# A change to a kernel

A Trainium2 kernel in Tile. Each change is traced through the code before it is run; then its result is given, and at the end why.

## The reference

~~~python
import numpy as np
import jax
import jax.numpy as jnp
def _softmax(x, axis=-1):
    return jax.nn.softmax(x, axis=axis)
def _gelu(x):
    return jax.nn.gelu(x, approximate=True)
def _silu(x):
    return jax.nn.silu(x)
def _sigmoid(x):
    return jax.nn.sigmoid(x)
def _layernorm(x, axis=-1, eps=1e-05):
    m = jnp.mean(x, axis=axis, keepdims=True)
    v = jnp.var(x, axis=axis, keepdims=True)
    return (x - m) / jnp.sqrt(v + eps)
def _scatter_add(tgt, idx, src, axis=0):
    return tgt.at[idx].add(src)
def _segment_sum(src, seg, n):
    return jax.ops.segment_sum(src, seg, n)
kernel_name = 'mk_cond_resid_d2_seqx_r4_6b2098'
def setup_inputs(seed: int=0):
    np.random.seed(seed)
    _w = jnp.asarray
    def _rec_inputs():
        import jax
        import jax.numpy as jnp
        _rk = jax.random.key(seed)
        x = -0.0003929 + 0.9999 * jax.random.normal(jax.random.fold_in(_rk, 1), (128, 64, 256), jnp.float32)
        _lenS = 64 - jax.random.randint(jax.random.fold_in(_rk, 7), (128,), 0, max(1, 64 // 4) + 1, jnp.int32)
        _lenS2 = 64 - jax.random.randint(jax.random.fold_in(_rk, 8), (128,), 0, max(1, 64 // 4) + 1, jnp.int32)
        itok_B_0_2 = jax.random.randint(jax.random.fold_in(_rk, 11), (128,), 0, 3, jnp.int32)
        condB_zX = jax.random.uniform(jax.random.fold_in(_rk, 12), (128,), jnp.float32, 0.0, 0.983423)
        condB_zY = jax.random.uniform(jax.random.fold_in(_rk, 13), (128,), jnp.float32, 0.0, 0.979075)
        condB_zR = jax.random.uniform(jax.random.fold_in(_rk, 14), (128,), jnp.float32, 0.0, 0.9968)
        return (x, itok_B_0_2, condB_zX, condB_zY, condB_zR)
    x, itok_B_0_2, condB_zX, condB_zY, condB_zR = _rec_inputs()
    def _L0_cond_setup():
        import jax, jax.numpy as jnp
        import numpy as np
        B, S, D, F, E = (8, 512, 256, 1024, 5)
        def _dense(x, wi_, wo_):
            return jax.nn.relu(x @ wi_) @ wo_
        key = jax.random.key(seed)
        ks = jax.random.split(key, 9)
        sc = 0.02
        return {'hidden_states': jax.random.normal(ks[0], (B, S, D), jnp.float32), 'type_label': jax.random.randint(ks[1], (B,), 0, E, jnp.int32), 'wi': jax.random.normal(ks[2], (E, D, F), jnp.float32) * sc, 'wo': jax.random.normal(ks[3], (E, F, D), jnp.float32) * sc, 'swi': jax.random.normal(ks[4], (2, D, F), jnp.float32) * sc, 'swo': jax.random.normal(ks[5], (2, F, D), jnp.float32) * sc, 'g1': jax.random.normal(ks[6], (3 * D, D), jnp.float32) * sc, 'g2': jax.random.normal(ks[7], (D, 3), jnp.float32) * sc}
    _L0_cond_all = _L0_cond_setup()
    _L0_cond_in = {k: v for k, v in _L0_cond_all.items() if k in ('wi', 'wo', 'swi', 'swo', 'g1', 'g2')}
    del _L0_cond_all
    def _L1_cond_setup():
        import jax, jax.numpy as jnp
        import numpy as np
        key = jax.random.key(seed)
        k1, k2, k3, k4 = jax.random.split(key, 4)
        B, H, W = (64, 256, 256)
        return {'y': jax.random.uniform(k1, (B, H, W), dtype=jnp.float32), 'zX': jax.random.uniform(k2, (B, 1), dtype=jnp.float32), 'zY': jax.random.uniform(k3, (B, 1), dtype=jnp.float32), 'zR': jax.random.uniform(k4, (B, 1), dtype=jnp.float32), 'dx': 1, 'dy': 1}
    _L1_cond_all = _L1_cond_setup()
    _L1_cond_in = {k: v for k, v in _L1_cond_all.items() if k in ()}
    del _L1_cond_all
    return {'x': x, 'itok_B_0_2': itok_B_0_2, 'condB_zX': condB_zX, 'condB_zY': condB_zY, 'condB_zR': condB_zR, 'L0_cond_wi': _L0_cond_in['wi'], 'L0_cond_wo': _L0_cond_in['wo'], 'L0_cond_swi': _L0_cond_in['swi'], 'L0_cond_swo': _L0_cond_in['swo'], 'L0_cond_g1': _L0_cond_in['g1'], 'L0_cond_g2': _L0_cond_in['g2']}
def reference(x, itok_B_0_2, condB_zX, condB_zY, condB_zR, L0_cond_wi, L0_cond_wo, L0_cond_swi, L0_cond_swo, L0_cond_g1, L0_cond_g2):
    import jax
    import jax.numpy as jnp
    def _L0_cond_ref(hidden_states, type_label, wi, wo, swi, swo, g1, g2):
        import jax, jax.numpy as jnp
        import numpy as np
        B, S, D, F, E = (8, 512, 256, 1024, 5)
        def _dense(x, wi_, wo_):
            return jax.nn.relu(x @ wi_) @ wo_
        x = hidden_states
        s0 = _dense(x, swi[0], swo[0])
        s1 = _dense(x, swi[1], swo[1])
        wi_sel = wi[type_label]
        wo_sel = wo[type_label]
        h = jax.nn.relu(jnp.einsum('bsd,bdf->bsf', x, wi_sel))
        eo = jnp.einsum('bsf,bfd->bsd', h, wo_sel)
        gate_in = jnp.concatenate([eo[:, 0], s0[:, 0], s1[:, 0]], axis=-1)
        w = jax.nn.softmax(jax.nn.relu(gate_in @ g1) @ g2, axis=-1)
        w = w[:, :, None, None]
        return eo * w[:, 0] + s0 * w[:, 1] + s1 * w[:, 2]
    def _L1_cond_ref(y, zX, zY, zR, dx, dy):
        import jax, jax.numpy as jnp
        import numpy as np
        yp_x = jnp.pad(y, ((0, 0), (0, 0), (1, 1)), mode='reflect')
        lap_x = (yp_x[:, :, :-2] - 2.0 * y + yp_x[:, :, 2:]) / (dx * dx)
        yp_y = jnp.pad(y, ((0, 0), (1, 1), (0, 0)), mode='reflect')
        lap_y = (yp_y[:, :-2, :] - 2.0 * y + yp_y[:, 2:, :]) / (dy * dy)
        du_dt = zX[:, :, None] * lap_x + zY[:, :, None] * lap_y + zR[:, :, None] * y * (1.0 - y)
        return du_dt
    x = x + _L0_cond_ref(x, itok_B_0_2, L0_cond_wi, L0_cond_wo, L0_cond_swi, L0_cond_swo, L0_cond_g1, L0_cond_g2)
    x = x + _L1_cond_ref(x, condB_zX[:, None], condB_zY[:, None], condB_zR[:, None], 1, 1)
    return x
_drawn_inputs = setup_inputs
def setup_inputs(seed=0):
    import zlib
    import numpy as np
    out = dict(_drawn_inputs(seed))
    spreads = {}
    factors = {'L0_cond_g1': 8.0, 'L0_cond_g2': 8.0}
    for name, (base, spread) in spreads.items():
        noise = np.random.default_rng([zlib.crc32(name.encode()), seed]).standard_normal(out[name].shape)
        drawn = base * np.exp(spread * noise) if base else spread * noise
        out[name] = jnp.asarray(drawn.astype(out[name].dtype))
    for name, factor in factors.items():
        out[name] = (out[name] * factor).astype(out[name].dtype)
    return out
~~~

## The kernel

This version passes the check below. Parts that the changes do not touch are left out, as marked.

~~~python
from contextlib import ExitStack
import concourse.bass as bass
import concourse.tile as tile
from concourse import mybir
from concourse._compat import with_exitstack
from concourse.masks import make_identity
F32 = mybir.dt.float32
F32R = mybir.dt.float32r
I32 = mybir.dt.int32
AF = mybir.ActivationFunctionType
ALU = mybir.AluOpType
AX = mybir.AxisListType
SP = mybir.EngineType.SP
P = 128
B, S, D, F = 128, 64, 256, 1024
NE = 5
NF = F // P
NQ = NF // 2
NB = 4
NU = B // NB + NE * (NB - 1) // NB
NSLOT = NU * NB
NQUAD = (B // NB - 3 * NE + 3) // 4
NPAIR = (B // NB - NE + 2) // 2
NBIG = NPAIR - 2 * NQUAD
NSURE = B // NB + 1 - 2 * NPAIR
HALF = NBIG - 1
UH = 2 * NPAIR + NSURE - 1
GROUPS = [(2 * NB * g, 2 * NB) for g in range(2 * NQUAD, NPAIR)] + [(u * NB, NB) for u in range(2 * NPAIR, UH)]
GROUPS.insert(HALF, (UH * NB, NB // 2))
NRUN = len(GROUPS)
GROUPS += [(u * NB, NB) for u in range(UH, NU)]
NG = len(GROUPS)
ST = 4
NT = S // ST
NP = NT // 2
N = ST * B
LAG = 2
EI = 100
NWARM = 8
# ... lines 40 to 42 left out
def cond_resid_kernel(ctx: ExitStack, tc: tile.TileContext, xg, xs, xn, itok, z, we, ws, g1, g2, out):
    nc = tc.nc
    const = ctx.enter_context(tc.tile_pool(name="const", bufs=1))
    wpool = ctx.enter_context(tc.tile_pool(name="wpool", bufs=8))
    win = ctx.enter_context(tc.tile_pool(name="win", bufs=2))
    pool4 = ctx.enter_context(tc.tile_pool(name="pool4", bufs=25))
    small = ctx.enter_context(tc.tile_pool(name="small", bufs=16))
    opool = ctx.enter_context(tc.tile_pool(name="opool", bufs=4))
    ppool = ctx.enter_context(tc.tile_pool(name="ppool", bufs=6, space=bass.MemoryType.PSUM))
    pseed = ctx.enter_context(tc.tile_pool(name="pseed", bufs=2, space=bass.MemoryType.PSUM))
    dram = ctx.enter_context(tc.tile_pool(name="dram", bufs=1, space=bass.MemoryType.DRAM))
    eo_d = dram.tile([NSLOT * NT, ST * D], F32, name="eo_d")
    sh_d = dram.tile([4, P, ST * D], F32, name="sh_d")
    wo_d = [dram.tile([P, 2 * 2 * D], F32, name=f"wo_d{i}") for i in range(2 * NQ)]
    wi_d = [dram.tile([P, 2, 7, P], F32, name=f"wi_d{i}") for i in range(2 * NQ)]
    def psum(name):
        return ppool.tile([P, 512], F32, tag="ps", name=name)
    def seeded(name):
        return pseed.tile([P, 512], F32, tag="pb", name=name)
    def slot4(name, dtype=F32R):
        return pool4.tile([P, 2, 512], dtype, tag="t4", name=name)
    def slot2(name, dtype=F32):
        return small.tile([P, 512], dtype, tag="s2", name=name)
    def mm(out_ap, lhsT, rhs, start, stop):
        tc.keep_in_program_order(
            nc.tensor.matmul(out_ap, lhsT=lhsT, rhs=rhs, start=start, stop=stop, skip_group_check=True)
        )
    class Ordered:
        on = False
        def __init__(self, engine):
            self.engine = engine
        def __getattr__(self, name):
            call = getattr(self.engine, name)
            def keep(*args, **kwargs):
                ins = call(*args, **kwargs)
                return tc.keep_in_program_order(ins) if Ordered.on else ins
            return keep
    vec, act, gps = (Ordered(engine) for engine in (nc.vector, nc.scalar, nc.gpsimd))
    def in_order(on):
        Ordered.on = on
    def dma(dst, src):
        tc.keep_in_program_order(nc.sync.dma_start(dst, src))
    def split(dst_hi, dst_lo, src, lo_eng):
        act.activation(dst_hi, src, AF.Copy)
        lo_eng.tensor_tensor(dst_lo, src, dst_hi.bitcast(F32), ALU.subtract)
    wsr, wop, wip = {}, {}, {}
    def load_ws(u, c0=0, c1=512):
        if u not in wsr:
            wsr[u] = slot4(f"wsr{u}", F32)
        e, q = divmod(u, NQ)
        dma(wsr[u][:, :, c0:c1], ws[e, :, 2 * q : 2 * q + 2, c0:c1])
    def slotw(name, shape, dtype):
        return wpool.tile(shape, dtype, tag="wo", name=name)
    def load_raw(u, src):
        wsr[u] = slotw(f"wsr{u}", [P, 2, 512], F32)
        dma(wsr[u], src)
    def split_wo(u):
        wop[u] = slotw(f"wo{u}", [P, 2, 2, D], F32R)
        split(wop[u][:, :, 0, :], wop[u][:, :, 1, :], wsr[u][:, :, 256:512], vec)
    def flat_wo(u):
        return wop[u].rearrange("p a b c -> p (a b c)").bitcast(F32)
    def keep_wo(u):
        dma(wo_d[u], flat_wo(u))
    def load_wo(u):
        wop[u] = slotw(f"wo{u}", [P, 2, 2, D], F32R)
        dma(flat_wo(u), wo_d[u])
    wsum = {}
    def sum_wi(u, eng):
        r = wsr[u]
        s = wsum[u] = slot2(f"wsum{u}")
        s1, s2, s3, s4 = (s[:, i * P : (i + 1) * P] for i in range(4))
        a11, a12, a21, a22 = (r[:, i, j * P : (j + 1) * P] for i in range(2) for j in range(2))
        eng.tensor_tensor(s1, a21, a22, ALU.add)
        eng.tensor_tensor(s2, s1, a11, ALU.subtract)
        eng.tensor_tensor(s3, a11, a21, ALU.subtract)
        eng.tensor_tensor(s4, a12, s2, ALU.subtract)
    def split_wi(u, parts=(0, 1)):
        r = wsr[u]
        if 0 in parts:
            wip[u] = win.tile([P, 2, 7, P], F32R, tag="w", name=f"wi{u}")
        w, a22 = wip[u], r[:, 1, P : 2 * P]
        blocks = ((A11, A22, r[:, 0, 0:256]), (A22, S1, a22)), ((S1, S4 + 1, wsum[u]),)
        for part in parts:
            for b0, b1, src in blocks[part]:
                dst = w[:, :, b0:b1, :].rearrange("p h b c -> p h (b c)")
                split(dst[:, 0, :], dst[:, 1, :], src, vec)
    def keep_wi(u):
        dma(wi_d[u], wip[u].bitcast(F32))
    def load_wi(n, q):
        u = (n % 2) * NQ + q
        w = win.tile([P, 2, 7, P], F32R, tag="w", name=f"wi{n}_{q}")
        dma(w.bitcast(F32), wi_d[u])
        wip[n * NQ + q] = w
    xraw, xop, xsum = {}, {}, {}
    def load_x(p, order=((0, 0), (1, 0), (0, 1), (1, 1))):
        for k, l in order:
            xraw[p, k, l] = slot2(f"xr{p}_{k}{l}")
            dma(xraw[p, k, l], xs[2 * p + l, :, k, :])
    def by_batch(ap):
        return ap.rearrange("p (j s) -> p j s", s=S)
    def sum_x(p, i, eng):
        b11, b12, b21, b22 = (xraw[p, k, l] for k in range(2) for l in range(2))
        like = by_batch if p >= EI else (lambda ap: ap)
        x = xsum[p, i] = slot2(f"xt{p}_{i}")
        a, b = {
            T1: lambda: (b12, b11),
            T2: lambda: (b22, like(xsum[p, T1])),
            T3: lambda: (b22, b12),
            T4: lambda: (b21, like(xsum[p, T2])),
        }[i]()
        eng.tensor_tensor(like(x), a, b, ALU.subtract)
    def split_x(p, i, eng):
        src = {B11: (0, 0), B21: (1, 0), B22: (1, 1)}
        src = xraw[(p,) + src[i]] if i in src else xsum[p, i]
        x = xop[p, i] = slot4(f"x{p}_{i}")
        like = by_batch if p >= EI and i in (B11, B21, B22) else (lambda ap: ap)
        split(like(x[:, 0, :]), like(x[:, 1, :]), src, eng)
    def behind(first, dst, load):
        gps.tensor_copy(dst[..., 0:1], first[..., 0:1])
        load()
    def load_ws_behind(first, u, c0, c1):
        if u not in wsr:
            wsr[u] = slot4(f"wsr{u}", F32)
        behind(first, wsr[u][:, 0, c0:c1], lambda: load_ws(u, c0, c1))
# ... lines 167 to 179 left out
    idle = small.tile([P, 512], mybir.dt.bfloat16, tag="s2", name="idle")
# ... lines 181 to 185 left out
    it_i = const.tile([P, 1], I32, name="it_i")
    nc.gpsimd.dma_start(it_i, itok)
    zt = const.tile([P, 3], F32, name="zt")
    g1t = opool.tile([P, ST + 2, D], F32, tag="yb", name="g1t")
    g2t = const.tile([P, 2, 3], F32, name="g2t")
    ident = const.tile([P, P], F32, name="ident")
    tab = const.tile([1, NSLOT + NU + 1], I32, name="tab")
    gidx = const.tile([P, NT], I32, name="gidx")
    gone = const.tile([P, 1], I32, name="gone")
    def order_batches():
        make_identity(nc, ident)
        tri = const.tile([P, P], F32, name="tri")
# ... lines 198 to 201 left out
        ones = const.tile([P, P], F32, name="ones")
        gps.memset(ones, 1.0)
        tables = slot2("below"), slot2("part")
        below, part = (t[:, 0 : 16 * NE * NE].rearrange("p (a b) -> p a b", b=4 * NE) for t in tables)
# ... lines 206 to 210 left out
        io_i = const.tile([P, NSLOT], I32, name="io_i")
        gps.iota(io_i, pattern=[[1, NSLOT]], base=0, channel_multiplier=0)
        io = const.tile([P, NSLOT], F32, name="io")
        vec.tensor_copy(io, io_i)
        bc_i = const.tile([P, 1], I32, name="bc_i")
        gps.iota(bc_i, pattern=[[0, 1]], base=0, channel_multiplier=1)
        bc = const.tile([P, 1], F32, name="bc")
        vec.tensor_copy(bc, bc_i)
        it = const.tile([P, 1], F32, name="it")
        vec.tensor_copy(it, it_i)
        vec.tensor_scalar(it, it, 0.0, float(NE - 1), ALU.max, ALU.min)
        oh = const.tile([P, NE], F32, name="oh")
# ... lines 223 to 227 left out
        rank = const.tile([P, NE], F32, name="rank")
        vec.tensor_copy(rank, pm[:, 0:NE])
        cnt = const.tile([P, NE], I32, name="cnt")
        vec.tensor_scalar(cnt, pm[:, NE : 2 * NE], float(NB - 1), None, ALU.add)
        cntb = const.tile([P, NE], I32, name="cntb")
        vec.tensor_scalar(cntb, cnt, -NB, None, ALU.bitwise_and)
        size = const.tile([P, 4, NE], F32, name="size")
        upto = const.tile([P, 4, NE], F32, name="upto")
# ... lines 236 to 248 left out
        base = const.tile([P, 4 * NE + 1], F32, name="base")
        vec.memset(base[:, 0:1], 0.0)
        vec.tensor_reduce(base[:, 1:], part, AX.X, ALU.add)
        shift = const.tile([P, 4, NE], F32, name="shift")
# ... lines 253 to 257 left out
        inside = const.tile([P, 3, NE], F32, name="inside")
# ... lines 259 to 263 left out
        slot = const.tile([P, 1], F32, name="slot")
        vec.tensor_reduce(slot, rank, AX.X, ALU.add)
        gf = const.tile([P, NT], F32, name="gf")
        slot16 = const.tile([P, 1], F32, name="slot16")
# ... lines 268 to 271 left out
        own = const.tile([P, NSLOT], F32, name="own")
# ... lines 273 to 276 left out
        ge = [const.tile([1, NU], F32, name=f"ge{i}") for i in range(4)]
        gt = const.tile([1, NU], F32, name="gt")
# ... lines 279 to 298 left out
    def clear_spare():
        zero = pool4.tile([P, ST * D], F32, tag="t4", name="zero")
        gps.memset(zero, 0.0)
        r0, r1 = UH * NB * NT, NSLOT * NT
        for r in range(r0, r1, P):
            n = min(P, r1 - r)
            dma(eo_d[r : r + n, :], zero[:n, :])
    graw, gw, gxr, gx, gval = {}, {}, {}, {}, {}
    spare = {}
    def own(g, key, make):
        if g < NRUN:
            return make()
        if key not in spare:
            spare[key] = make()
        return spare[key]
    def group_tile(g, shape, dtype, name):
        pool, tag = (pool4, "t4") if GROUPS[g][1] > NB else (small, "s2")
        return own(g, name, lambda: pool.tile(shape, dtype, tag=tag, name=f"{name}{g}"))
    def load_batches(s0, n, dst):
        for j0 in range(0, n, NB):
            _, vals = nc.values_load_multi_w_load_instructions(
                tab[0:1, s0 + j0 : s0 + j0 + NB], engines=(SP,), min_val=0, max_val=B - 1,
                skip_runtime_bounds_check_because="the table's entries are bounded on the chip",
            )
            for j in range(min(NB, n)):
                dma(dst(j0 + j), xg[bass.ds(vals[j], 1), :, :].rearrange("o p k -> p (o k)"))
    def load_group_x(g):
        s0, n = GROUPS[g]
        xr = gxr[g] = group_tile(g, [P, n, 2 * S], F32, "gxr")
        load_batches(s0, n, lambda j: xr[:, j, :])
    def expert_of(slot):
        u = slot // NB
        return nc.values_load(
            tab[0:1, NSLOT + u : NSLOT + u + 1], engines=(SP,), min_val=0, max_val=NE - 1,
            skip_runtime_bounds_check_because="the table's entries are bounded on the chip",
        )
    def group_expert(g):
        gval[g] = expert_of(GROUPS[g][0])
    def load_fours(n):
        s0 = (n - EI) * 4 * NB
        gval[n] = expert_of(s0)
        if n == EI:
            load_we(n, 0)
        xr = [opool.tile([P, ST + 2, D], F32, tag="yb", name=f"xr{n}_{l}") for l in range(2)]
        xr = [t.rearrange("p r d -> p (r d)")[:, 0 : 4 * S * NB].rearrange("p (j c) -> p j c", c=2 * S) for t in xr]
        load_batches(s0, 4 * NB, lambda j: xr[j // (2 * NB)][:, j % (2 * NB), :])
        for k in range(2):
            for l in range(2):
                xraw[n, k, l] = xr[l][:, :, k * S : (k + 1) * S]
    def load_we(n, q):
        load_raw(n * NQ + q, we[bass.ds(gval[n], 1), :, 2 * q : 2 * q + 2, :].rearrange("o p f c -> p (o f) c"))
    def load_group_w(g):
        group_expert(g)
        for h in range(NQ):
            r = own(g, ("raw", h), lambda: slot4(f"gwr{g}_{h}", F32))
            dma(r, we[bass.ds(gval[g], 1), :, 2 * h : 2 * h + 2, :].rearrange("o p f c -> p (o f) c"))
            graw[g, 2 * h], graw[g, 2 * h + 1] = r[:, 0, :], r[:, 1, :]
    def load_group(g):
        load_group_w(g)
        load_group_x(g)
    def load_first_group():
        load_group_x(0)
        group_expert(0)
        for f in range(NF):
            graw[0, f] = slot2(f"gwr0_{f}")
            dma(graw[0, f], we[bass.ds(gval[0], 1), :, f, :].rearrange("o p c -> p (o c)"))
    def split_group_x(g):
        hi = group_tile(g, [P, 2, GROUPS[g][1], S], F32R, "gxh")
        lo = group_tile(g, [P, 2, GROUPS[g][1], S], F32R, "gxl")
        src = gxr.pop(g).rearrange("p j (k s) -> p k j s", k=2)
        act.activation(hi, src, AF.Copy)
        gps.tensor_tensor(lo, src, hi.bitcast(F32), ALU.subtract)
        gx[g] = (hi.rearrange("p k j s -> p k (j s)"), lo.rearrange("p k j s -> p k (j s)"))
    def split_group_w(g, f):
        w = own(g, ("w", f), lambda: slot4(f"gw{g}_{f}"))
        split(w[:, 0, :], w[:, 1, :], graw[g, f], vec)
        gw[g, f] = w
    eot, yb, sh = {}, {}, {}
    wgt = const.tile([P, 3], F32, name="wgt")
    cz = const.tile([P, 3], F32, name="cz")
    gate_in = {}
    def gather(dst, src, idx):
        nc.gpsimd.indirect_dma_start(
            out=dst, out_offset=None, in_=src, in_offset=bass.IndirectOffsetOnAxis(ap=idx, axis=0)
        )
    def load_eo(t):
        eot[t] = pool4.tile([P, ST * D], F32, tag="t4", name=f"eo{t}")
        gather(eot[t], eo_d[:, :], gidx[:, t : t + 1])
    def load_y(t):
        yb[t] = opool.tile([P, ST + 2, D], F32, tag="yb", name=f"yb{t}")
        dma(yb[t][:, 2:, :], xn[:, t * ST : (t + 1) * ST, :])
    def load_gate():
        eog = small.tile([P, D], F32, tag="s2", name="eog")
        gather(eog, eo_d.rearrange("r (s d) -> (r s) d", d=D)[:, :], gone)
        gate_in["eo"] = eog
    def load_sh(t):
        for j in range(2):
            sh[t, j] = pool4.tile([P, ST, D], F32, tag="t4", name=f"sh{t}_{j}")
            dma(sh[t, j].rearrange("p s d -> p (s d)"), sh_d[2 * t + j])
    def load_row():
        row = gate_in["row"] = small.tile([P, 2, D], F32, tag="s2", name="row")
        for j in range(2):
            dma(row[:, j, :], sh_d[j, :, 0:D])
    def gate_shared():
        g = gate_in["s"] = small.tile([P, 4, P], F32, tag="s2", name="gis")
        pt = psum("pt_s")
        for i in range(4):
            tc.keep_in_program_order(
                nc.tensor.transpose(
                    pt[:, i * P : (i + 1) * P], gate_in["row"][:, i // 2, (i % 2) * P : (i % 2 + 1) * P], ident
                )
            )
        vec.tensor_copy(g.rearrange("p i c -> p (i c)"), pt)
    def gate_expert():
        g = gate_in["e"] = small.tile([P, 2, P], F32, tag="s2", name="gie")
        pt = psum("pt_e")
        for i in range(2):
            tc.keep_in_program_order(
                nc.tensor.transpose(pt[:, i * P : (i + 1) * P], gate_in["eo"][:, i * P : (i + 1) * P], ident)
            )
        vec.tensor_copy(g.rearrange("p i c -> p (i c)"), pt[:, 0 : 2 * P])
    def gate_hidden(src, blocks, name):
        ph = psum(name)
        for m in range(2):
            for i, block in enumerate(blocks):
                rhs = gate_in[src][:, i, :]
                mm(ph[:, m * P : (m + 1) * P], g1t[:, block, m * P : (m + 1) * P], rhs, i == 0, i == len(blocks) - 1)
        return ph[:, 0 : 2 * P]
    def gate_hidden_s():
        gate_in["hs"] = small.tile([P, 2 * P], F32, tag="s2", name="ghs")
        vec.tensor_copy(gate_in["hs"], gate_hidden("s", range(2, 6), "pgs"))
    def gate_hidden_e():
        gh = gate_in["h"] = small.tile([P, 2, P], F32, tag="s2", name="gh")
        flat = gh.rearrange("p m c -> p (m c)")
        vec.tensor_tensor(flat, gate_hidden("e", range(2), "pge"), gate_in["hs"], ALU.add)
        vec.tensor_scalar(flat, flat, 0.0, None, ALU.max)
    def gate_weights():
# ... lines 436 to 438 left out
        nmx = const.tile([P, 1], F32, name="nmx")
        lg = const.tile([P, 3], F32, name="lg")
# ... lines 441 to 444 left out
        sm = const.tile([P, 1], F32, name="sm")
# ... lines 446 to 448 left out
    def step_factors():
        vec.tensor_add(cz[:, 0:1], zt[:, 0:1], zt[:, 1:2])
        vec.tensor_scalar(cz[:, 0:1], cz[:, 0:1], -2.0, 1.0, ALU.mult, ALU.add)
        vec.tensor_add(cz[:, 0:1], cz[:, 0:1], zt[:, 2:3])
        vec.tensor_scalar(cz[:, 1:2], zt[:, 2:3], -1.0, None, ALU.mult)
        vec.tensor_scalar(cz[:, 2:3], zt[:, 1:2], 2.0, None, ALU.mult)
    def add_y(t, src, j, rows):
        y = yb[t][:, 2 + rows[0] : 2 + rows[-1] + 1, :]
        vec.scalar_tensor_tensor(y, src, wgt[:, j : j + 1], y, ALU.mult, ALU.add)
    def start_y(t, half):
        e = eot[t].rearrange("p (s d) -> p s d", d=D)
        add_y(t, e[:, 2 * half : 2 * half + 2, :], 0, (2 * half, 2 * half + 1))
    def halo(t):
        if t == 0:
            act.activation(yb[0][:, 1:2, :], yb[0][:, 3:4, :], AF.Copy)
        else:
            act.activation(yb[t][:, 0:2, :], yb[t - 1][:, ST : ST + 2, :], AF.Copy)
    dif = {}
    def half_rows(t, half):
        if t == 0:
            return (2, 2) if half == 0 else (4, 1)
        if t == NT - 1:
            return (1, 2) if half == 0 else (3, 1)
        return (1 + 2 * half, 2)
    def edges(dst, c, eng):
        if eng is act:
            act.activation(dst[..., 0 : D : D - 1], c[..., 1 : D - 1 : D - 3], AF.Copy, scale=2.0)
        else:
            eng.tensor_scalar(dst[..., 0 : D : D - 1], c[..., 1 : D - 1 : D - 3], 2.0, None, ALU.mult)
    def diffuse_a(t, half, eng=gps, edge=gps):
        y = yb[t]
        r0, n = half_rows(t, half)
        c = y[:, r0 : r0 + n, :]
        a, b, q = (small.tile([P, 2, D], F32, tag="s2", name=f"l{k}{t}_{r0}") for k in "abq")
        dif[t, half] = a[:, :n, :], b[:, :n, :], q[:, :n, :], c
        act.activation(q[:, :n, :], c, AF.Identity, bias=cz[:, 0:1], scale=cz[:, 1:2])
        eng.tensor_tensor(a[:, :n, 1 : D - 1], c[:, :, 0 : D - 2], c[:, :, 2:D], ALU.add)
        edges(a[:, :n, :], c, edge)
        eng.tensor_tensor(b[:, :n, :], y[:, r0 - 1 : r0 - 1 + n, :], y[:, r0 + 1 : r0 + 1 + n, :], ALU.add)
    def diffuse_b(t, half, step):
        a, b, q, c = dif[t, half]
        if step == 0:
            vec.tensor_mul(q, q, c)
        elif step == 1:
            vec.scalar_tensor_tensor(q, a, zt[:, 0:1], q, ALU.mult, ALU.add)
        else:
            vec.scalar_tensor_tensor(q, b, zt[:, 1:2], q, ALU.mult, ALU.add)
            diffuse_end(t, half)
    def diffuse_end(t, half):
        a, b, q, c = dif.pop((t, half))
        r0, n = half_rows(t, half)
        s0 = ST * t + r0 - 2
        dma(out[:, s0 : s0 + n, :], q)
    ha, hb, accs, late = {}, {}, {}, []
    def tokens(n):
        return n if n >= EI else n // 2
    def product(dst, w, i, x, start, stop):
        for j, (wp, xp) in enumerate(((0, 0), (0, 1), (1, 0))):
            mm(dst, w[:, wp, i, :], x[:, xp, :], start and j == 0, stop and j == 2)
    def hidden(store, key, src):
        h = slot4(f"h{key[0]}_{key[1]}{'ab'[store is hb]}")
        act.activation(h[:, 0, :], src, AF.Relu)
        vec.scalar_tensor_tensor(h[:, 1, :], src, 0.0, h[:, 0, :].bitcast(F32), ALU.max, ALU.subtract)
        store[key] = h
    def run(work):
        for w in work:
            w()
    def finish_late():
        run(late)
        late.clear()
    def unit(n, q, gaps, hooks):
# ... lines 520 to 522 left out
        pa = psum(f"pa{n}_{q}")
        pb = seeded(f"pb{n}_{q}")
        product(pa, w, A11, xop[p, B11], True, False)
        act.activation(pb, pa, AF.Copy)
        finish_late()
        run(gaps[0])
        run(hooks[0])
        product(pb, w, S2, xop[p, T2], False, False)
        product(pa, w, A12, xop[p, B21], False, True)
        u2 = slot2(f"u2_{n}_{q}")
        act.activation(u2, pb, AF.Copy)
        hidden(ha, (n, f), pa)
        run(gaps[1])
        run(hooks[1])
        product(pb, w, S3, xop[p, T3], False, False)
        pd = psum(f"pd{n}_{q}")
        product(pd, w, S1, xop[p, T1], True, False)
        u3 = slot2(f"u3_{n}_{q}")
        act.activation(u3, pb, AF.Copy)
        c22 = slot2(f"c22_{n}_{q}")
        vec.tensor_tensor(c22, pd, u3, ALU.add)
        run(gaps[2])
        run(hooks[2])
        product(pb, w, A22, xop[p, T4], False, True)
        product(pd, w, S4, xop[p, B22], False, True)
        hidden(hb, (n, f + 1), c22)
        hidden(ha, (n, f + 1), pb)
        vec.tensor_tensor(pd, pd, u2, ALU.add)
        late.append(lambda: hidden(hb, (n, f), pd))
        run(hooks[3])
    def plain_weights(u, raw):
        w = slot4(f"wi_plain{u}").rearrange("p h c -> p (h c)").rearrange("p (h f c) -> p h f c", h=2, f=2)
        split(w[:, 0, :, :], w[:, 1, :, :], raw[:, :, 0:256], vec)
        return w
    def plain_tile(n, q, l, w, x, bank, apart=False):
        ps = [bank(f"pu{n}_{q}{l}{f}") for f in range(2)]
        todo = [(k, j, wp, xp) for k in range(2) for j, (wp, xp) in enumerate(((0, 0), (0, 1), (1, 0)))]
        order = [(f, *t) for f in range(2) for t in todo] if apart else [(f, *t) for t in todo for f in range(2)]
        for f, k, j, wp, xp in order:
            mm(ps[f], w[:, wp, f, k * P : (k + 1) * P], x[k][:, xp, :], k + j == 0, k == 1 and j == 2)
        return [lambda f=f: hidden((ha, hb)[l], (n, 2 * q + f), ps[f]) for f in range(2)]
    def plain_units():
        x12 = slot4("x12")
        w = []
        def weights(u):
            w.append(plain_weights(u, wsr[u]))
        def tile(u, l, bank=psum):
            return plain_tile(0, u, l, w[u], (xop[0, B11], xop[0, B21]) if l == 0 else (x12, xop[0, B22]), bank)
        split_x(0, B11, vec)
        weights(0)
# ... lines 573 to 582 left out
        sum_wi(2, gps)
        wide, narrow = tile_a(0, 0)
        run(tile(1, 0))
        run(wide)
# ... lines 587 to 597 left out
    def row_work(n, l, i, fs, wide):
        store = (ha, hb)[l]
        u0 = n * NQ if n >= EI else n % 2 * NQ
        def one(f):
            key = n, l, i
            if key not in accs:
                accs[key] = ppool.tile([P, 2, D], F32, tag="ps", name=f"acc{n}_{l}{i}")
# ... lines 605 to 611 left out
            else:
                mm(accs[key][:, 0, :], h[:, 1, cols], wo[:, 0, :], False, f == NF - 1)
                if f == NF - 1:
                    evacuate(n, l, i)
        return [lambda f=f: one(f) for f in fs]
    def tile_a(n, q):
        fs = (2 * q, 2 * q + 1)
        if n == 2 * NP - 1:
            return [[w for f in fs for i in range(ST) for w in row_work(n, 0, i, (f,), wide)] for wide in (True, False)]
        return [[w for i in range(ST) for w in row_work(n, 0, i, fs, wide)] for wide in (True, False)]
    def tile_b(n, rows, fs=range(NF)):
        return [[w for i in rows for w in row_work(n, 1, i, fs, wide)] for wide in (True, False)]
    def evacuate(n, l, i):
        acc = accs.pop((n, l, i))
        if n >= EI:
            o = small.tile([P, D], F32, tag="s2", name=f"eo{n}_{l}{i}")
            act.activation(o, acc[:, 0, :], AF.Copy)
            vec.tensor_add(o, acc[:, 1, :], o)
            r0 = ((n - EI) * 4 * NB + l * 2 * NB) * S + i * P
            dma(eo_d.rearrange("r (s d) -> (r s) d", d=D)[r0 : r0 + P, :], o)
        elif n < 2:
            if i == 0:
                sh[l, n] = pool4.tile([P, ST, D], F32, tag="t4", name=f"sh{l}_{n}")
# ... lines 635 to 637 left out
            if i == ST - 1:
                dma(sh_d[2 * l + n], sh.pop((l, n)).rearrange("p s d -> p (s d)"))
        else:
            t = n // 2 * 2 + l
            for half in (0,) if n == 2 * NP - 1 else (1, 0):
                add_y(t, acc[:, half, :], 1 + n % 2, (i, i))
    def item(n, before, bg):
        last, first = n == 2 * NP - 1, n == 0
        for q in range(NQ):
            hooks = [bg.get((q, j), []) for j in range(4)]
            if first and q < 2:
                gaps = None
            elif q == 0:
                wide, narrow = before
                gaps = [wide[: len(wide) // 2], wide[len(wide) // 2 :], narrow]
            else:
                wide, narrow = tile_a(n, q - 1)
                gaps = [wide[:5], wide[5:], narrow]
            if first and q == 0:
                plain_units()
            elif last and q == NQ - 1:
                end_unit(n, gaps, hooks)
            elif not first or q > 1:
                unit(n, q, gaps, hooks)
        if last:
            return None
        wide, narrow = tile_a(n, NQ - 1)
        run(row_work(n, 1, 0, range(NF - 2), True))
        finish_late()
        run(wide)
        run(narrow)
        run(bg.get((NQ, 0), []))
        rest = row_work(n, 1, 0, (NF - 2, NF - 1), True)
        w1, _ = tile_b(n, (1,))
        run(rest + w1 + tile_b(n, (0, 1))[1])
        run(bg.get((NQ, 1), []))
        return tile_b(n, (2, 3))
    last_raw, last_op = {}, {}
    def load_last(n):
        q, p = NQ - 1, n // 2
        last_raw["w"] = slot4("w_last", F32)
        dma(last_raw["w"][:, :, 0:256], ws[n % 2, :, 2 * q : 2 * q + 2, 0:256])
        last_raw["x"] = slot2("x_last")
        dma(last_raw["x"], xs[2 * p + 1, :, 0, :])
    def split_last_w(n):
        last_op["w"] = plain_weights("_last", last_raw["w"])
    def split_last_x(n):
        x = last_op["x"] = slot4("x12_last")
        split(x[:, 0, :], x[:, 1, :], last_raw["x"], vec)
    def diagonals():
        d = slot2("diag")
        last_op["d"] = [d[:, i * P : (i + 1) * P] for i in range(3)]
        for dst, f in zip(last_op["d"], (zt[:, 0:1], zt[:, 1:2], cz[:, 2:3])):
            act.activation(dst, ident, AF.Copy, scale=f)
    def end_unit(n, gaps, hooks):
# ... lines 693 to 696 left out
        run(out_a)
        for g in gaps:
            run(g)
        for h in hooks:
            run(h)
        for i in range(ST):
            for wide in (True, False):
                run(row_work(n, 0, i, (2 * q, 2 * q + 1), wide))
        diffuse_a(t - 1, 0, vec, act)
        out_b = plain_tile(n, q, 1, w, (last_op["x"], xop[p, B22]), psum, True)
# ... lines 707 to 726 left out
        qb, qc = (small.tile([P, D], F32, tag="s2", name=f"end_q{k}") for k in "bc")
        lb, lc = (psum(f"lin_{k}")[:, 0:D] for k in "bc")
        def beside(dst, row, stop=False):
            mm(dst[:, 1:D], dx, row[:, 0 : D - 1], False, False)
            mm(dst[:, 0 : D - 1], dx, row[:, 1:D], False, False)
            mm(dst[:, 0 : D : D - 1], dx, row[:, 1 : D - 1 : D - 3], False, stop)
# ... lines 733 to 746 left out
        diffuse_b(t, 1, 2)
        vec.tensor_tensor(qc, lc, qc, ALU.add)
        nc.scalar.dma_start(out[:, S - 1, :], qc)
        vec.tensor_tensor(qb, lb, qb, ALU.add)
        nc.sync.dma_start(out[:, S - 2, :], qb)
    hbuf, gacc, total = {}, {}, []
    def up(g, f):
        w, (xh, xl), cols = gw[g, f], gx[g], GROUPS[g][1] * S
        ps = own(g, ("up", f % 2), lambda: (seeded if f % 2 and cols == 512 else psum)(f"up{g}_{f}"))
        todo = [(k, wp, xx) for k in range(2) for wp, xx in ((0, xh), (0, xl), (1, xh))]
        for i, (k, wp, xx) in enumerate(todo):
            mm(ps[:, :cols], w[:, wp, k * P : (k + 1) * P], xx[:, k, :], i == 0, i == len(todo) - 1)
        hi = own(g, ("h", f), lambda: slot2(f"gh{g}_{f}", F32R))
        lo = slot2(f"gl{g}_{f}", F32R) if cols == 512 else hi[:, 256:512]
        act.activation(hi[:, :cols], ps[:, :cols], AF.Relu)
        vec.scalar_tensor_tensor(
            lo[:, :cols], ps[:, :cols], 0.0, hi[:, :cols].bitcast(F32), ALU.max, ALU.subtract
        )
        hbuf[g, f] = hi, lo
    def down(g, fs):
        w = [gw.pop((g, f)) for f in fs]
        m = GROUPS[g][1] * S // P
        h = [hbuf.pop((g, f)) for f in fs]
        if fs[0] == 0:
            gacc[g] = [
                own(g, ("acc", i), lambda: ppool.tile([P, 2, D], F32, tag="ps", name=f"gacc{g}_{i}")) for i in range(m)
            ]
        for i in range(m):
            for j, f in enumerate(fs):
                mm(gacc[g][i], h[j][0][:, i * P : (i + 1) * P], w[j][:, :, 256:512], f == 0, False)
        for i in range(m):
            for j, f in enumerate(fs):
                mm(gacc[g][i][:, 0, :], h[j][1][:, i * P : (i + 1) * P], w[j][:, 0, 256:512], False, f == NF - 1)
            if fs[-1] == NF - 1 and g != NRUN - 1:
                store_group(g, i)
    def store_group(g, i):
        acc = gacc[g][i]
        o = own(g, ("o", i), lambda: small.tile([P, D], F32, tag="s2", name=f"ge{g}_{i}"))
        act.activation(o, acc[:, 0, :], AF.Copy)
        vec.tensor_add(o, acc[:, 1, :], o)
        r0 = GROUPS[g][0] * S + i * P
        dma(eo_d.rearrange("r (s d) -> (r s) d", d=D)[r0 : r0 + P, :], o)
    def ahead(g, f):
        if g >= NRUN:
            return
        if f == 0:
            if g == NRUN - 3:
                slots = nc.values_load(
                    tab[0:1, NSLOT + NU : NSLOT + NU + 1], min_val=0, max_val=NSLOT,
                    skip_runtime_bounds_check_because="the table's entries are bounded on the chip",
                )
                total.append(slots)
            if g + 1 < NRUN:
                if g <= NBIG and g != HALF:
                    load_group_w(g + 1)
                if g != HALF:
                    load_group_x(g + 1)
            if g < 2:
                reload(g)
            for u in range(3 * g, min(3 * g + 3, 2 * NQ)):
                load_wo(u)
            if g == NRUN - 2:
                load_x(1)
            if g == NRUN - 1:
                load_wi(2, 0)
                load_wi(2, 1)
                load_row()
        if f == 5 and g < 2:
            again(g)
        if g + 1 == HALF and f == 4:
            load_group_x(g + 2)
        if f == 6 and (g + 1 == HALF or NBIG <= g < NRUN - 2):
            load_group_w(g + 2)
        if g == 0 and f + FIRST < NF:
            split_group_w(0, f + FIRST)
        if g == HALF + 1 and f + 6 < NF:
            split_group_w(g, f + 6)
        if g + 1 < NRUN:
            if f == (0 if g == HALF else 4):
                split_group_x(g + 1)
            if g != HALF or f < 6:
                split_group_w(g + 1, f)
        elif f < 7:
            if f < 4:
                sum_x(1, T1 + f, gps)
            split_x(1, (B11, B21, T2, T3, T1, T4, B22)[f], vec)
    def stream(g0, g1):
        steps = [(g, tuple(range(f, f + LAG))) for g in range(g0, g1) for f in range(0, NF, LAG)]
        for i in range(len(steps) + 1):
            if i < len(steps):
                for f in steps[i][1]:
                    ahead(steps[i][0], f)
                    up(steps[i][0], f)
            if i >= 1:
                down(*steps[i - 1])
    def join(*parts):
        bg = {}
        for part in parts:
            for k, v in part.items():
                bg.setdefault(k, []).extend(v)
        return bg
    def at(k, *work):
        return {divmod(k, 4): list(work)}
    FIRST = 4
    def out_parts(u):
        split_wo(u)
        if u < 2 * NQ:
            keep_wo(u)
    def in_parts(u, parts):
        split_wi(u, parts)
        if 1 in parts and u < 2 * NQ:
            keep_wi(u)
    UNITS = list(range(2 * NQ)) + list(range(EI * NQ, (EI + NQUAD) * NQ))
    def load_unit(u):
        if u in wsr:
            return
        if u < 2 * NQ:
            load_ws(u)
        else:
            load_we(*divmod(u, NQ))
    def weights_of(n, first=0):
        parts = []
        for q in range(first, NQ):
            v = UNITS.index(n * NQ + q)
            own, *behind = UNITS[v : v + 4]
            if len(behind) > 0:
                parts.append(at(4 * q, lambda u=behind[0]: in_parts(u, (0,))))
                parts.append(at(4 * q + 1, lambda u=behind[0]: in_parts(u, (1,))))
            parts.append(at(4 * q + 2, lambda u=own: out_parts(u)))
            if len(behind) > 1:
                parts.append(at(4 * q + 3, lambda u=behind[1]: sum_wi(u, vec)))
            if len(behind) > 2:
                parts.append(at(4 * q + 3, lambda u=behind[2]: load_unit(u)))
        return join(*parts)
    def reload(u):
        e, q = divmod(u, NQ)
        load_raw(u, ws[e, :, 2 * q : 2 * q + 2, :])
    def again(u):
        sum_wi(u, gps)
        split_wi(u)
        keep_wi(u)
        wip.pop(u)
    ordering = order_batches()
    def order():
        next(ordering, None)
    bg = join(
        at(8, lambda: split_x(0, T1, vec), lambda: split_x(0, T4, vec), lambda: sum_wi(3, vec), lambda: load_ws(4)),
        weights_of(0, 2),
        at(14, order),
        at(16, order),
        at(17, order),
    )
    left = item(0, ([], []), bg)
    def next_fours(n, sums, splits):
        return join(
            *(at(k, lambda i=i: sum_x(n, i, vec)) for i, k in zip((T1, T2, T3, T4), sums)),
            *(
                at(k, lambda i=i: split_x(n, i, gps if i == B22 else vec))
                for i, k in zip((B11, T2, B21, T3, T1, T4, B22), splits)
            ),
        )
    bg = join(
        weights_of(1),
        at(2, order),
        at(3, lambda: load_fours(EI)),
        at(8, lambda: dma(zt, z)),
        at(11, clear_spare, lambda: dma(g1t, g1), lambda: dma(g2t, g2)),
        next_fours(EI, (10, 12, 14, 15), (15, 16, 16, 16, 16, 17, 17)),
    )
    left = item(1, left, bg)
    for n in range(EI, EI + NQUAD):
        parts = [weights_of(n)]
        if n + 1 < EI + NQUAD:
            parts += [
                at(0, lambda: load_fours(n + 1)),
                next_fours(n + 1, (6, 10, 14, 15), (15, 16, 16, 16, 16, 17, 17)),
            ]
        else:
            parts += [
                at(12, load_first_group),
                at(16, lambda: split_group_x(0), *(lambda f=f: split_group_w(0, f) for f in range(FIRST))),
            ]
        left = item(n, left, join(*parts))
    wide, narrow = left
    run(wide + narrow)
    in_order(False)
    stream(0, NRUN)
    tc.mark_branch_hint_location("seldom", "LikelyTaken", (mybir.EngineType.PE,))
    with tc.If(total[0] > UH * NB, label="seldom"):
        for g in range(NRUN, NG):
            load_group(g)
            split_group_x(g)
            for f in range(NF):
                split_group_w(g, f)
            stream(g, g + 1)
    in_order(True)
    for i in range(len(gacc[NRUN - 1])):
        store_group(NRUN - 1, i)
    def ahead_w(n):
        return {
            (q, 3): [lambda m=n + (q + 2) // NQ, r=(q + 2) % NQ: load_wi(m, r)]
            for q in range(NQ)
            if n * NQ + q + 2 < 2 * NP * NQ - 1
        }
    def next_x(p):
        if p == NP:
            return {}
        if p == 2:
            sums, splits, eng, slow = (8, 9, 10, 11), (12, 15, 14, 16, 16, 17, 16), gps, (B11, B21, B22)
        else:
            sums, splits, eng, slow = (10, 12, 14, 15), (15, 16, 16, 16, 16, 17, 17), vec, (B22,)
        return join(
            at(4, lambda: load_x(p)),
            *(at(k, lambda i=i: sum_x(p, i, eng)) for i, k in zip((T1, T2, T3, T4), sums)),
            *(
                at(k, lambda i=i: split_x(p, i, gps if i in slow else vec))
                for i, k in zip((B11, T2, B21, T3, T1, T4, B22), splits)
            ),
        )
    def diffusion(t, k, with_halo=True, second=3, steps=(0, 1, 2)):
        parts = [at(k, lambda: halo(t))] if with_halo else []
        for half in range(2):
            i = k + second * half
            parts.append(at(i, lambda half=half: diffuse_a(t, half)))
            for step in range(3):
                parts.append(at(i + 2 + steps[step] * half + step * (1 - half), lambda half=half, step=step: diffuse_b(t, half, step)))
        return join(*parts)
    def starts(t, k, apart=1):
        return join(*(at(k + apart * half, lambda half=half: start_y(t, half)) for half in range(2)))
    def sums(t, k):
        work = []
        for j in range(2):
            for half in range(2):
                rows = 2 * half, 2 * half + 1
                work.append(
                    lambda j=j, rows=rows: add_y(t, sh[t, j][:, rows[0] : rows[1] + 1, :], 1 + j, rows)
                )
        work += [lambda half=half: start_y(t, half) for half in range(2)]
        return join(*(at(k + i, w) for i, w in enumerate(work)))
    left = [], []
    for p in range(1, NP):
        ta, tb = 2 * p, 2 * p + 1
        for e in range(2):
            n = 2 * p + e
            parts = [ahead_w(n)]
            if n == 2:
                load_gate()
                parts.append(at(0, gate_shared))
                parts.append(at(1, gate_hidden_s))
                parts.append(at(4, lambda: load_y(0)))
                parts.append(at(5, step_factors))
                parts.append(at(4, gate_expert))
                parts.append(at(6, gate_hidden_e, lambda: load_y(2)))
                parts.append(at(7, lambda: load_sh(0)))
# ... lines 1001 to 1040 left out
def kernel(x, itok_B_0_2, condB_zX, condB_zY, condB_zR, L0_cond_wi, L0_cond_wo, L0_cond_swi, L0_cond_swo, L0_cond_g1, L0_cond_g2):
# ... lines 1042 to 1045 left out
    def weights(wi, wo):
        wi, wo = np.asarray(wi), np.asarray(wo)
        e = wi.shape[0]
        a = wi.reshape(e, 2, P, NF, P).transpose(0, 2, 3, 1, 4).reshape(e, P, NF, 2 * P)
        b = wo.reshape(e, NF, P, D).transpose(0, 2, 1, 3)
        return np.ascontiguousarray(np.concatenate([a, b], axis=-1))
# ... lines 1052 to 1063 left out
    args = [
        nc.dram_tensor(f"{n}_in", a.shape, mybir.dt.from_np(a.dtype), kind="ExternalInput").ap()
        for n, a in arrays.items()
    ]
    args.append(nc.dram_tensor("y_out", (B, S, D), F32, kind="ExternalOutput").ap())
# ... lines 1069 to 1073 left out
~~~

## The check

Each version is built for the chip and then run in the instruction-level simulator with its race detector on. The run must end, and the outputs must be finite and agree with the reference within bounds. A version can fail by a data race, a semaphore race, a deadlock, NaN or inf, wrong values, a read of memory that it has not written, or a refusal by the build. The simulator fills memory that was never written with NaN and refuses most reads of bytes that still belong to an earlier tile. Tile gives a tile its slot at its first write; tiles of one tag take their slots in the order in which the code first writes them, while other ready work may be reordered; a deadlock over slots is found when the kernel is built.

## Change 1, to the kernel above

~~~diff
--- before.py
+++ after.py
@@ -546,8 +546,12 @@
         product(pb, w, A22, xop[p, T4], False, True)
         product(pd, w, S4, xop[p, B22], False, True)
         hidden(hb, (n, f + 1), c22)
-        hidden(ha, (n, f + 1), pb)
-        vec.tensor_tensor(pd, pd, u2, ALU.add)
+        soon = n < 2 or n >= EI
+        for is_sum in (soon, not soon):
+            if is_sum:
+                vec.tensor_tensor(pd, pd, u2, ALU.add)
+            else:
+                hidden(ha, (n, f + 1), pb)
         late.append(lambda: hidden(hb, (n, f), pd))
         run(hooks[3])
     def plain_weights(u, raw):
@@ -648,8 +652,7 @@
             if first and q < 2:
                 gaps = None
             elif q == 0:
-                wide, narrow = before
-                gaps = [wide[: len(wide) // 2], wide[len(wide) // 2 :], narrow]
+                gaps = before
             else:
                 wide, narrow = tile_a(n, q - 1)
                 gaps = [wide[:5], wide[5:], narrow]
@@ -671,7 +674,8 @@
         w1, _ = tile_b(n, (1,))
         run(rest + w1 + tile_b(n, (0, 1))[1])
         run(bg.get((NQ, 1), []))
-        return tile_b(n, (2, 3))
+        wide, narrow = tile_b(n, (2, 3))
+        return [wide[: len(wide) // 2], wide[len(wide) // 2 :], narrow]
     last_raw, last_op = {}, {}
     def load_last(n):
         q, p = NQ - 1, n // 2
@@ -771,14 +775,18 @@
             gacc[g] = [
                 own(g, ("acc", i), lambda: ppool.tile([P, 2, D], F32, tag="ps", name=f"gacc{g}_{i}")) for i in range(m)
             ]
-        for i in range(m):
+        def wide(i):
             for j, f in enumerate(fs):
                 mm(gacc[g][i], h[j][0][:, i * P : (i + 1) * P], w[j][:, :, 256:512], f == 0, False)
-        for i in range(m):
+        def narrow(i):
             for j, f in enumerate(fs):
                 mm(gacc[g][i][:, 0, :], h[j][1][:, i * P : (i + 1) * P], w[j][:, 0, 256:512], False, f == NF - 1)
-            if fs[-1] == NF - 1 and g != NRUN - 1:
+            if fs[-1] == NF - 1:
                 store_group(g, i)
+        work = [lambda i=i, part=part: part(i) for part in (wide, narrow) for i in range(m)]
+        if (g, fs[-1]) == (NRUN - 1, NF - 1):
+            return work
+        run(work)
     def store_group(g, i):
         acc = gacc[g][i]
         o = own(g, ("o", i), lambda: small.tile([P, D], F32, tag="s2", name=f"ge{g}_{i}"))
@@ -819,12 +827,12 @@
             load_group_w(g + 2)
         if g == 0 and f + FIRST < NF:
             split_group_w(0, f + FIRST)
-        if g == HALF + 1 and f + 6 < NF:
-            split_group_w(g, f + 6)
+        if g == HALF + 1 and f + 4 < NF:
+            split_group_w(g, f + 4)
         if g + 1 < NRUN:
             if f == (0 if g == HALF else 4):
                 split_group_x(g + 1)
-            if g != HALF or f < 6:
+            if g != HALF or f < 4:
                 split_group_w(g + 1, f)
         elif f < 7:
             if f < 4:
@@ -834,11 +842,13 @@
         steps = [(g, tuple(range(f, f + LAG))) for g in range(g0, g1) for f in range(0, NF, LAG)]
         for i in range(len(steps) + 1):
             if i < len(steps):
+                in_order(steps[i][0] == HALF)
                 for f in steps[i][1]:
                     ahead(steps[i][0], f)
                     up(steps[i][0], f)
             if i >= 1:
-                down(*steps[i - 1])
+                rest = down(*steps[i - 1])
+        return rest
     def join(*parts):
         bg = {}
         for part in parts:
@@ -896,7 +906,7 @@
         at(16, order),
         at(17, order),
     )
-    left = item(0, ([], []), bg)
+    left = item(0, None, bg)
     def next_fours(n, sums, splits):
         return join(
             *(at(k, lambda i=i: sum_x(n, i, vec)) for i, k in zip((T1, T2, T3, T4), sums)),
@@ -911,7 +921,7 @@
         at(3, lambda: load_fours(EI)),
         at(8, lambda: dma(zt, z)),
         at(11, clear_spare, lambda: dma(g1t, g1), lambda: dma(g2t, g2)),
-        next_fours(EI, (10, 12, 14, 15), (15, 16, 16, 16, 16, 17, 17)),
+        next_fours(EI, (10, 12, 14, 16), (16, 16, 16, 16, 16, 17, 17)),
     )
     left = item(1, left, bg)
     for n in range(EI, EI + NQUAD):
@@ -919,7 +929,7 @@
         if n + 1 < EI + NQUAD:
             parts += [
                 at(0, lambda: load_fours(n + 1)),
-                next_fours(n + 1, (6, 10, 14, 15), (15, 16, 16, 16, 16, 17, 17)),
+                next_fours(n + 1, (6, 10, 14, 16), (16, 16, 16, 16, 16, 17, 17)),
             ]
         else:
             parts += [
@@ -927,10 +937,10 @@
                 at(16, lambda: split_group_x(0), *(lambda f=f: split_group_w(0, f) for f in range(FIRST))),
             ]
         left = item(n, left, join(*parts))
-    wide, narrow = left
-    run(wide + narrow)
+    for work in left:
+        run(work)
     in_order(False)
-    stream(0, NRUN)
+    rest = stream(0, NRUN)
     tc.mark_branch_hint_location("seldom", "LikelyTaken", (mybir.EngineType.PE,))
     with tc.If(total[0] > UH * NB, label="seldom"):
         for g in range(NRUN, NG):
@@ -940,8 +950,6 @@
                 split_group_w(g, f)
             stream(g, g + 1)
     in_order(True)
-    for i in range(len(gacc[NRUN - 1])):
-        store_group(NRUN - 1, i)
     def ahead_w(n):
         return {
             (q, 3): [lambda m=n + (q + 2) // NQ, r=(q + 2) % NQ: load_wi(m, r)]
@@ -983,15 +991,14 @@
                 )
         work += [lambda half=half: start_y(t, half) for half in range(2)]
         return join(*(at(k + i, w) for i, w in enumerate(work)))
-    left = [], []
+    left = (rest, [], [])
     for p in range(1, NP):
         ta, tb = 2 * p, 2 * p + 1
         for e in range(2):
             n = 2 * p + e
             parts = [ahead_w(n)]
             if n == 2:
-                load_gate()
-                parts.append(at(0, gate_shared))
+                parts.append(at(0, load_gate, gate_shared))
                 parts.append(at(1, gate_hidden_s))
                 parts.append(at(4, lambda: load_y(0)))
                 parts.append(at(5, step_factors))
~~~

### Trace

1. The diff, hunk by hunk.
   - `unit`: the order of the `pd` sum and of `hidden(ha, (n, f + 1), pb)` depends on `soon`. Touches PSUM `pd` and `pb`, and one t4 tile.
   - `item`, q == 0: `gaps = before`, so `before` is now a triple.
   - `item`, return: the split into three moves here.
   - `down`: work becomes `wide`/`narrow` closures. The last step of group NRUN-1 is returned unrun, and its store moves into `narrow`.
   - `ahead`: the splits of group HALF+1 move from 6+2 to 4+4 (t4).
   - `stream`: `in_order(...)` per step; returns `rest`.
   - `item(0, None, bg)`.
   - `next_fours` twice: the T4 sum moves from 15 to 16, the B11 split from 15 to 16.
   - Driver: `for work in left`, `rest = stream(0, NRUN)`, the trailing `store_group` loop removed.
   - `left = (rest, [], [])`; `load_gate` moves into hook 0 of item 2.

2. Constants. NU = 32 + 15//4 = 35, NSLOT = 140, NQUAD = 5, NPAIR = 14, NBIG = 4, NSURE = 5, HALF = 3, UH = 32. Groups 0, 1, 2 and 4 have 8 batches, group 3 has 2, groups 5 to 8 have 4. NRUN = 9; groups 9 to 11 are the seldom ones, of 4 batches.

3. `unit`. With `soon` true the tuple is (True, False): sum, then hidden. With it false: hidden, then sum. Each runs once. Can the earlier sum read an unfinished `pd`? It is traced after `product(pd, w, S4, ...)`, and `u2` was written by `act.activation(u2, pb, AF.Copy)` much earlier. `hidden(hb, (n, f), pd)` still sits in `late`, after the sum. The `pb` hidden touches neither `pd` nor `u2`. Closed.

4. The triple. Item 0 with q < 2 takes `gaps = None` and never looks at `before`, so None is harmless. Items 1 and EI.. receive `[wide[:8], wide[8:], narrow]`, since tile_b over rows 2 and 3 gives 16 closures, the same cut as before. After the last quad item the driver runs all three in order, equal to the old `wide + narrow`. The line that passes `left` on among items 2 to 15 is left out; only `item`'s return is printed, and it is consistent with `before`.

5. `down`. For g = 0, fs = (0, 1): `gacc` is made, then `work` is wide 0..3, narrow 0..3, the old matmul order. `part=part` and `i=i` bind early; `h`, `w`, `fs` and `g` belong to that call. At fs = (6, 7) of groups 0 to 7 `narrow` stores. For g = 8, m = 256/128 = 2: four closures come back, including `store_group(8, i)`. `stream(0, 9)` ends at i = 36 with `down(8, (6, 7))`, so `rest` is that list. Inside the If, `stream` returns None and nobody uses it.

6. Where does `rest` run? `unit(2, 0)` does `product(pa, ...)`, the copy to `pb`, `finish_late()`, then `run(gaps[0])`, which is `rest`. Until then, across the If, these remain live: two `gacc8` banks, `gh8_6` and `gh8_7` (s2, `lo` lies in `hi[:, 256:512]`), `gw8_6` and `gw8_7` (t4). Does the If still find slots, since nothing inside it can release them?

7. PSUM tag ps, 6 slots. In the If cols = 256, so both `("up", 0)` and `("up", 1)` use `psum`, plus two `("acc", i)`: 4. With `gacc8` that is 6 of 6, and the old code also held `gacc8` until after the If. Later `pa2_0` is written with gacc8 still held: 3 banks. Fits.

8. Tag s2, 16 slots. Spare tiles in the If: `gxr`, `gxh`, `gxl` = 3, `("h", f)` = 8, `("o", i)` = 2, so 13; `own` reuses them for groups 10 and 11. Held outside: `row` from `load_row()` at ahead(8, 0), read only by `gate_shared`; and now gh8_6 and gh8_7. 13 + 1 + 2 = 16, exactly full. Is there a seventeenth? `xr1_*` (4) and `xt1_*` (4) have their last readers in `sum_x(1, ...)` or `split_x(1, ...)` at f = 0..6 of group 8, all before the If. `gxh8`/`gxl8` end with up(8, 7). `ge7_*` go out by DMA. `eog` is now later than the If, as before. `idle` is written in lines partly left out; no printed line uses it later. On the printed lines the count just fits.

9. Tag t4, 25 slots. The If takes 4 raw + 8 `("w", f)` = 12; xop[1, *] holds 7; gw8_6, gw8_7 hold 2: 21. Fits.

10. Accumulation across the If. The Trainium skill's PSUM page says a `first_mm` matmul clears the bits of its own bank and quadrants only. gacc8 owns whole banks, the If's groups and `pa2_0` are other tiles and banks, and `rest` has `f == 0` false, so it adds. Closed.

11. Split move. Group 4: at g = 3, f = 0..3 splits 0..3; at g = 4, `f + 4 < NF` for f = 0..3 splits 4..7. `up(4, 0)` reads gw4_0 and `up(4, 4)` reads gw4_4, split at ahead(4, 0). No index is missed or doubled. `graw[4, *]` was filled at ahead(2, 6). At ahead(4, 1), t4 holds about 2 gwr4, 6 gw4, 2 gx4, 2 gw3, 4 gwr5 and 2 gw5 = 18, below 25.

12. `in_order(steps[i][0] == HALF)`. On only for group 3's steps, including the `down(2, (6, 7))` that follows up(3, 1). Can program order form a cycle with PSUM? gacc2 has 4 banks, up3_0 and up3_1 two more: 6. The next write, up3_2, comes after the relu and max-subtract of up3_0 in program order. gacc3 comes after `store_group(2, i)`, also earlier. Every wait points backwards. At ahead(3, 0) t4 holds roughly 2 gw2, 8 gw3, gxr4, 4 gwr4, gxh4, gxl4 and gw4_0 = 18. At i = len(steps) the flag keeps False from group 8. `in_order(True)` follows the If. No cycle.

13. `next_fours`. Key 16 is (4, 0), 17 is (4, 1), both run by `bg.get((NQ, ...))`. Sums precede splits in the join, so T4's sum at 16 reads `xsum[n, T2]` from 12, and its split is at 17. T1, T2, T3 are summed by 14. The first consumer is the next item. The raw halves in `opool` were already held to 17 by B22. Closed.

14. `load_gate` in hook 0. The gather reads `eo_d`; group 8's stores are in `gaps[0]`, and `run(hooks[0])` comes after `run(gaps[0])`. Left outside the item it would have been traced ahead of those stores; the move keeps the read after the write. `gate_in["eo"]` is first read by `gate_expert` at key 4, `gate_in["row"]` was loaded at group 8. `load_eo` calls are not all printed, but any in items from 2 hook 0 onward follow the stores.

15. Forecast. The riskiest access is the deferred `rest`: it holds two s2 tiles across the If, filling 16 of 16, and its stores must precede the gate gather. The count in step 8 and `run(gaps[0])` before `run(hooks[0])` close both. No failing line was found; the exact s2 fit, beside left-out lines, is the remaining doubt. The version is expected to pass.

Verdict before the run: it passes the check (chance of passing: 80 in 100).

### Result

The version passed the check. It also gave the right result on a Trainium2 chip.

## Why change 1 passed

A near version produced NaN or inf:

~~~text
NonfiniteError: eo_d_81 has 768 nan elements, 2.34375% of the runs that the gather moves
~~~

From that version to this one:

~~~diff
--- before.py
+++ after.py
@@ -653,6 +653,5 @@
                 gaps = None
             elif q == 0:
-                wide, narrow = before
-                gaps = [wide[: len(wide) // 2], wide[len(wide) // 2 :], narrow]
+                gaps = before
             else:
                 wide, narrow = tile_a(n, q - 1)
@@ -676,5 +675,6 @@
         run(rest + w1 + tile_b(n, (0, 1))[1])
         run(bg.get((NQ, 1), []))
-        return tile_b(n, (2, 3))
+        wide, narrow = tile_b(n, (2, 3))
+        return [wide[: len(wide) // 2], wide[len(wide) // 2 :], narrow]
     last_raw, last_op = {}, {}
     def load_last(n):
@@ -776,5 +776,5 @@
                 own(g, ("acc", i), lambda: ppool.tile([P, 2, D], F32, tag="ps", name=f"gacc{g}_{i}")) for i in range(m)
             ]
-        for i in range(m):
+        def wide(i):
             for j, f in enumerate(fs):
                 mm(gacc[g][i], h[j][0][:, i * P : (i + 1) * P], w[j][:, :, 256:512], f == 0, False)
@@ -784,8 +784,8 @@
             if fs[-1] == NF - 1:
                 store_group(g, i)
+        work = [lambda i=i, part=part: part(i) for part in (wide, narrow) for i in range(m)]
         if (g, fs[-1]) == (NRUN - 1, NF - 1):
-            return [lambda i=i: narrow(i) for i in range(m)]
-        for i in range(m):
-            narrow(i)
+            return work
+        run(work)
     def store_group(g, i):
         acc = gacc[g][i]
@@ -907,5 +907,5 @@
         at(17, order),
     )
-    left = item(0, ([], []), bg)
+    left = item(0, None, bg)
     def next_fours(n, sums, splits):
         return join(
@@ -938,6 +938,6 @@
             ]
         left = item(n, left, join(*parts))
-    wide, narrow = left
-    run(wide + narrow)
+    for work in left:
+        run(work)
     in_order(False)
     rest = stream(0, NRUN)
@@ -992,5 +992,5 @@
         work += [lambda half=half: start_y(t, half) for half in range(2)]
         return join(*(at(k + i, w) for i, w in enumerate(work)))
-    left = rest, []
+    left = (rest, [], [])
     for p in range(1, NP):
         ta, tb = 2 * p, 2 * p + 1
@@ -999,6 +999,5 @@
             parts = [ahead_w(n)]
             if n == 2:
-                load_gate()
-                parts.append(at(0, gate_shared))
+                parts.append(at(0, load_gate, gate_shared))
                 parts.append(at(1, gate_hidden_s))
                 parts.append(at(4, lambda: load_y(0)))
~~~

The easiest place to break is the order between group 8's stores into `eo_d` and the gate gather. Change 1 defers the last `down` of group `NRUN - 1`, and with it `store_group(8, i)`, into item 2. The version holds because `left = (rest, [], [])` with `gaps = before` puts all of `rest` into `gaps[0]`, and `at(0, load_gate, gate_shared)` makes the gather part of `hooks[0]`. In `unit`, `run(gaps[0])` precedes `run(hooks[0])`.

The near version also deferred the stores, but called `load_gate()` before the item. Its gather was therefore traced ahead of both stores, so no earlier write of group 8's rows existed for it to depend on. Group 8 is slots 124 to 127, and `clear_spare` begins at `UH * NB` = 128, so those rows were still unwritten, hence NaN. The message fits: 768 elements are 3 rows of `D` = 256, and 768 of 128 * 256 = 32768 is 2.34375%. That they are group 8's rows is likely; the message names only `eo_d_81`.

Moving the call alone would not do: the old cut of two closures leaves the second, with `store_group(8, 1)`, in `gaps[1]`, after `hooks[0]` (not run).

The deciding rule comes from the code and the message: a read follows only writes traced before it. The earlier kernel was protected by its `store_group` loop, which ran before `load_gate()`.

The trace in hindsight. The forecast was right. Step 14 decided it: it set `run(gaps[0])` before `run(hooks[0])` and said that a gather left outside the item would be traced ahead of the stores, which is what the near version's run bears out.

Step 13 is partly false: "reads `xsum[n, T2]` from 12" holds only for the `EI` call; in the `n + 1` call, `(6, 10, 14, 16)`, T2 is summed at 10. Its order still holds. Its sentence that the raw halves in `opool` "were already held to 17 by B22" is true only of the `l` = 1 tile, which holds B22; the `l` = 0 tile, with B11 and B21, was held to 16 by the split of B21, and still is.

The other counts agree on recount: 9 run groups, 36 steps, 6 PSUM banks, 21 and 18 tiles of t4. The pass settles the doubt of step 8 over the s2 fit, where `idle` rests on lines partly left out, and that of step 4 over how `left` is passed on in later items.

To carry over. When stores are deferred into a later work list, check that every gather from that DRAM buffer is traced after the last deferred store, including how the list is cut among the gaps around the gather's hook.
